# A change to a kernel

A Trainium2 kernel in Tile for eight cores. Each change is traced through the code before it is run; then its result is given, and at the end why.

## The reference

~~~python
import numpy as np
import jax
import jax.numpy as jnp
def _softmax(x, axis=-1):
    return jax.nn.softmax(x, axis=axis)
def _gelu(x):
    return jax.nn.gelu(x, approximate=True)
def _silu(x):
    return jax.nn.silu(x)
def _sigmoid(x):
    return jax.nn.sigmoid(x)
def _layernorm(x, axis=-1, eps=1e-05):
    m = jnp.mean(x, axis=axis, keepdims=True)
    v = jnp.var(x, axis=axis, keepdims=True)
    return (x - m) / jnp.sqrt(v + eps)
def _scatter_add(tgt, idx, src, axis=0):
    return tgt.at[idx].add(src)
def _segment_sum(src, seg, n):
    return jax.ops.segment_sum(src, seg, n)
kernel_name = 'mk_adaln_d1_jaxref_r8_7e01bd'
def setup_float32(seed: int=0):
    np.random.seed(seed)
    _w = jnp.asarray
    def _L0_attn_setup():
        import jax, jax.numpy as jnp
        import numpy as np
        import math
        EMBED_DIM = 256
        NUM_HEADS = 16
        HEAD_DIM = EMBED_DIM // NUM_HEADS
        BATCH = 4
        SEQ = 256
        key = jax.random.key(0)
        ks = jax.random.split(key, 5)
        scale_qkv = 1.0 / math.sqrt(EMBED_DIM)
        x = jax.random.normal(ks[0], (BATCH, SEQ, EMBED_DIM), dtype=jnp.float32)
        w_qkv = jax.random.normal(ks[1], (3 * EMBED_DIM, EMBED_DIM), dtype=jnp.float32) * scale_qkv
        b_qkv = jnp.zeros((3 * EMBED_DIM,), dtype=jnp.float32)
        w_o = jax.random.normal(ks[2], (EMBED_DIM, EMBED_DIM), dtype=jnp.float32) * scale_qkv
        b_o = jnp.zeros((EMBED_DIM,), dtype=jnp.float32)
        return {'x': x, 'w_qkv': w_qkv, 'b_qkv': b_qkv, 'w_o': w_o, 'b_o': b_o}
    _L0_attn_in = _L0_attn_setup()
    def _L0_ffn_setup():
        import jax, jax.numpy as jnp
        import numpy as np
        TOP_P = 0.9
        S, B, H, I, E = (256, 4, 256, 512, 8)
        def _top_p_weights(probs, top_p):
            order = jnp.argsort(-probs, axis=-1)
            sp = jnp.take_along_axis(probs, order, axis=-1)
            cum = jnp.cumsum(sp, axis=-1)
            exceed = cum > top_p
            first_idx = jnp.argmax(exceed, axis=-1)
            first = jnp.arange(probs.shape[-1])[None, :] == first_idx[:, None]
            keep = ~exceed | first
            kept = jnp.where(keep, sp, 0.0)
            t_idx = jnp.arange(probs.shape[0])[:, None]
            return jnp.zeros_like(probs).at[t_idx, order].set(kept)
        key = jax.random.key(0)
        ks = jax.random.split(key, 5)
        scale = 0.02
        return {'hidden_states': jax.random.normal(ks[0], (S, B, H), dtype=jnp.float32), 'router_w': jax.random.normal(ks[1], (E, H), dtype=jnp.float32) * scale, 'gate_w': jax.random.normal(ks[2], (E, I, H), dtype=jnp.float32) * scale, 'up_w': jax.random.normal(ks[3], (E, I, H), dtype=jnp.float32) * scale, 'down_w': jax.random.normal(ks[4], (E, H, I), dtype=jnp.float32) * scale}
    _L0_ffn_in = _L0_ffn_setup()
    _L0_c = _w((lambda *s: np.random.randn(*s).astype(np.float32) * 0.05)(16, 256))
    _L0_wmod = _w((lambda *s: np.random.randn(*s).astype(np.float32) * 0.05)(256, 6 * 256) * 256 ** (-0.5))
    _d = {'L0_attn_x': _L0_attn_in['x'], 'L0_attn_w_qkv': _L0_attn_in['w_qkv'], 'L0_attn_b_qkv': _L0_attn_in['b_qkv'], 'L0_attn_w_o': _L0_attn_in['w_o'], 'L0_attn_b_o': _L0_attn_in['b_o'], 'L0_ffn_router_w': _L0_ffn_in['router_w'], 'L0_ffn_gate_w': _L0_ffn_in['gate_w'], 'L0_ffn_up_w': _L0_ffn_in['up_w'], 'L0_ffn_down_w': _L0_ffn_in['down_w'], 'L0_c': _L0_c, 'L0_wmod': _L0_wmod}
    _x0 = _d['L0_attn_x']
    _d['L0_attn_x'] = jax.random.normal(jax.random.fold_in(jax.random.key(0), 1), (16, 256, 256), dtype=_x0.dtype)
    del _x0
    return _d
def reference_float32(L0_attn_x, L0_attn_w_qkv, L0_attn_b_qkv, L0_attn_w_o, L0_attn_b_o, L0_ffn_router_w, L0_ffn_gate_w, L0_ffn_up_w, L0_ffn_down_w, L0_c, L0_wmod):
    def _L0_attn_ref(x, w_qkv, b_qkv, w_o, b_o):
        import jax, jax.numpy as jnp
        import numpy as np
        import math
        EMBED_DIM = 256
        NUM_HEADS = 16
        HEAD_DIM = EMBED_DIM // NUM_HEADS
        BATCH = 4
        SEQ = 256
        B, S, D = x.shape
        qkv = jnp.einsum('bsd,ed->bse', x, w_qkv) + b_qkv
        qkv = qkv.reshape(B, S, 3, NUM_HEADS, HEAD_DIM)
        qkv = jnp.transpose(qkv, (2, 0, 3, 1, 4))
        q, k, v = (qkv[0], qkv[1], qkv[2])
        scores = jnp.einsum('bhqd,bhkd->bhqk', q, k) / math.sqrt(HEAD_DIM)
        probs = jax.nn.softmax(scores, axis=-1)
        out = jnp.einsum('bhqk,bhkd->bhqd', probs, v)
        out = jnp.transpose(out, (0, 2, 1, 3)).reshape(B, S, D)
        return jnp.einsum('bsd,ed->bse', out, w_o) + b_o
    def _L0_ffn_ref(hidden_states, router_w, gate_w, up_w, down_w):
        import jax, jax.numpy as jnp
        import numpy as np
        TOP_P = 0.9
        S, B, H, I, E = (256, 4, 256, 512, 8)
        def _top_p_weights(probs, top_p):
            order = jnp.argsort(-probs, axis=-1)
            sp = jnp.take_along_axis(probs, order, axis=-1)
            cum = jnp.cumsum(sp, axis=-1)
            exceed = cum > top_p
            first_idx = jnp.argmax(exceed, axis=-1)
            first = jnp.arange(probs.shape[-1])[None, :] == first_idx[:, None]
            keep = ~exceed | first
            kept = jnp.where(keep, sp, 0.0)
            t_idx = jnp.arange(probs.shape[0])[:, None]
            return jnp.zeros_like(probs).at[t_idx, order].set(kept)
        s, b, h = hidden_states.shape
        x = hidden_states.reshape(-1, h)
        probs = jax.nn.softmax(x @ router_w.T, axis=-1)
        w = _top_p_weights(probs, TOP_P)
        out = jnp.zeros_like(x)
        n_exp = router_w.shape[0]
        for e in range(n_exp):
            g = jax.nn.silu(x @ gate_w[e].T)
            u = x @ up_w[e].T
            y = g * u @ down_w[e].T
            out = out + y * w[:, e:e + 1]
        return out.reshape(s, b, h)
    x = L0_attn_x
    mod = (_silu(L0_c) @ L0_wmod).reshape(L0_c.shape[0], 6, 1, -1)
    sa, ca, ga, sb, cb, gb = (mod[:, 0], mod[:, 1], mod[:, 2], mod[:, 3], mod[:, 4], mod[:, 5])
    ga = (2 * (ga >= 0) - 1) * jnp.maximum(jnp.abs(ga), 0.25)
    gb = (2 * (gb >= 0) - 1) * jnp.maximum(jnp.abs(gb), 0.25)
    h = _layernorm(x, axis=-1) * (1 + ca) + sa
    x = x + ga * _L0_attn_ref(h, L0_attn_w_qkv, L0_attn_b_qkv, L0_attn_w_o, L0_attn_b_o)
    h = _layernorm(x, axis=-1) * (1 + cb) + sb
    x = x + gb * _L0_ffn_ref(h, L0_ffn_router_w, L0_ffn_gate_w, L0_ffn_up_w, L0_ffn_down_w)
    return x
_drawn_inputs = setup_float32
def setup_float32(seed=0):
    import zlib
    import numpy as np
    out = dict(_drawn_inputs(seed))
    spreads = {'L0_attn_b_qkv': (0.0, 0.324), 'L0_attn_b_o': (0.0, 0.315)}
    factors = {'L0_ffn_router_w': 8.0, 'L0_ffn_gate_w': 8.0, 'L0_ffn_up_w': 8.0, 'L0_ffn_down_w': 8.0}
    for name, (base, spread) in spreads.items():
        noise = np.random.default_rng([zlib.crc32(name.encode()), seed]).standard_normal(out[name].shape)
        drawn = base * np.exp(spread * noise) if base else spread * noise
        out[name] = jnp.asarray(drawn.astype(out[name].dtype))
    for name, factor in factors.items():
        out[name] = (out[name] * factor).astype(out[name].dtype)
    return out
def setup_inputs():
    return {k: jnp.asarray(v).astype(jnp.bfloat16) for k, v in setup_float32(0).items()}
def reference(**inputs):
    out = reference_float32(**{k: v.astype(jnp.float32) for k, v in inputs.items()})
    return jax.tree.map(lambda v: v.astype(jnp.bfloat16), out)
~~~

## The kernel

This version passes the check below.

~~~python
from concourse import mybir
from concourse.masks import make_identity, make_upper_triangular
BF = mybir.dt.bfloat16
F32 = mybir.dt.float32
I32 = mybir.dt.int32
ACT = mybir.ActivationFunctionType
ALU = mybir.AluOpType
X = mybir.AxisListType.X
P = 128
E = 8
EULER = 2.718281828459045
def input_shard_spec():
    rows = ("core_a", "core_b", "hbm")
    return {"L0_attn_x": (rows, None, None), "L0_c": (rows, None)}
def kernel(tc, ins, outs):
    nc = tc.nc
    V, S, G, T, SY = nc.vector, nc.scalar, nc.gpsimd, nc.tensor, nc.sync
    x, c = ins["L0_attn_x"], ins["L0_c"]
    wqkv, bqkv = ins["L0_attn_w_qkv"], ins["L0_attn_b_qkv"]
    wo, bo = ins["L0_attn_w_o"], ins["L0_attn_b_o"]
    rw, gw, uw, dw = (ins["L0_ffn_router_w"], ins["L0_ffn_gate_w"], ins["L0_ffn_up_w"], ins["L0_ffn_down_w"])
    wmod = ins["L0_wmod"]
    out = outs[0]
    with (
        tc.sbuf_pool(name="const", bufs=1) as cp,
        tc.sbuf_pool(name="work", bufs=2) as wp,
        tc.psum_pool(name="ps", bufs=2) as pp,
    ):
        def ps(tag, dt=F32):
            return pp.tile([P, 512 if dt == F32 else 1024], dt, name=f"ps{tag}" + ("" if dt == F32 else "h"), tag=tag, bufs={"A": 4, "B": 2, "C": 2}[tag])
        x_sb = cp.tile([P, 4, 256], BF, name="x_sb")
        xv = x[:, :, :].rearrange("b (n p) d -> p (b n) d", p=P)
        SY.dma_start(out=x_sb[:, 0:2, :], in_=xv[:, 0:2, :])
        cT = cp.tile([P, 2, 2], BF, name="cT")
        S.dma_start(out=cT[:].rearrange("p b k -> p (b k)"), in_=c[:, :].rearrange("b (k p) -> p (b k)", p=P), allow_slow_non_contiguous=True)
        wm = [cp.tile([P, 2, 512], BF, name=f"wm{i}") for i in range(3)]
        wmv = wmod[:, :].rearrange("(k p) m -> p k m", p=P)
        S.dma_start(out=wm[0][:], in_=wmv[:, :, 0:512])
        SY.dma_start(out=x_sb[:, 2:4, :], in_=xv[:, 2:4, :])
        S.preload_act_table(ACT.Silu)
        wT = cp.tile([P, 2, 768], BF, name="wT")
        SY.dma_start_transpose(out=wT[:], in_=wqkv[:, :])
        rows = cp.tile([12, P], BF, name="rows")
        V.memset(rows[:], 0.0)
        G.dma_start(out=rows[0:8, :].rearrange("n (j r) -> n j r", r=32)[:, :, 0:16], in_=bqkv[0:512].rearrange("(n j r) -> n j r", n=8, j=4))
        G.dma_start(out=rows[8:10, :], in_=bqkv[512:768].rearrange("(n p) -> n p", p=P))
        G.dma_start(out=rows[10:12, :], in_=bo[:].rearrange("(n p) -> n p", p=P))
        rw_n = cp.tile([8, 256], BF, name="rw_n")
        SY.dma_start(out=rw_n[:], in_=rw[:, :])
        wo_n = cp.tile([P, 2, 256], BF, name="wo_n")
        SY.dma_start(out=wo_n[:], in_=wo[:, :].rearrange("(k p) d -> p k d", p=P))
        for i in range(1, 3):
            S.dma_start(out=wm[i][:], in_=wmv[:, :, 512 * i : 512 * i + 512])
        gT, uT, dT = [], [], []
        for e in range(E):
            for lst, nm, src, shp in ((gT, "g", gw, [P, 2, 512]), (uT, "u", uw, [P, 2, 512]), (dT, "d", dw, [P, 4, 256])):
                t = cp.tile(shp, BF, name=f"{nm}T{e}")
                SY.dma_start_transpose(out=t[:], in_=src[e])
                lst.append(t)
        dz = cp.tile([P, 512], BF, name="dz")
        V.memset(dz[:], 0.0)
        def warm(n):
            pz = ps("B")
            for _ in range(n):
                T.matmul(pz[:], lhsT=dz[:, 0:P], rhs=dz[:], start=True, stop=True)
        warm(8)
        mhalf = cp.tile([P, 4], F32, name="mhalf")
        V.memset(mhalf[:], -0.5)
        wqk = cp.tile([P, 2, 2, 16, 32], BF, name="wqk")
        V.memset(wqk[:], 0.0)
        ident = cp.tile([P, P], BF, name="ident")
        make_identity(nc, ident[:])
        upper = cp.tile([P, P], BF, name="upper")
        make_upper_triangular(nc, upper[:])
        io32 = cp.tile([P, P], I32, name="io32")
        G.iota(io32[:], [[1, P]], base=1, channel_multiplier=0)
        vp = [cp.tile([P, 2, 16, 17], BF, name=f"vp{b}") for b in range(2)]
        for b in range(2):
            V.memset(vp[b][:, :, :, 16:17], 1.0)
        identf = cp.tile([P, P], F32, name="identf")
        onesq = cp.tile([P, P], BF, name="onesq")
        iota1 = cp.tile([P, P], BF, name="iota1")
        tri = cp.tile([P, 8, 8], F32, name="tri")
        one16 = cp.tile([P, 1], F32, name="one16")
        V.memset(tri[:], 0.0)
        eul = cp.tile([P, 16], F32, name="eul")
        V.memset(eul[:], EULER)
        V.memset(onesq[:], 1.0)
        for e in range(1, 8):
            V.memset(tri[:, e, 0:e], 1e-30)
        scf = cp.tile([P, 2, 2], F32, name="scf")
        sch = cp.tile([P, 2, 2], BF, name="sch")
        scl = cp.tile([P, 2, 2], BF, name="scl")
        S.activation(scf[:], cT[:], ACT.Silu)
        S.preload_act_table(ACT.Exp)
        parts = [(k, s) for k in range(2) for s in (sch, scl)]
        def mod_part(i):
            pm = ps("C")
            for m in range(4):
                for n, (k, sc) in enumerate(parts):
                    T.matmul(pm[:, 2 * m : 2 * m + 2], lhsT=wm[i][:, k, 128 * m : 128 * m + 128], rhs=sc[:, :, k], start=n == 0, stop=n == 3)
            md = cp.tile([P, 2, 2, 2], F32, name=f"mod{i}")
            V.tensor_copy(md[:], pm[:, 0:8].rearrange("p (w k b) -> p w k b", w=2, k=2))
            return md[:, 0], md[:, 1]
        c1 = cp.tile([P, 2, 2], F32, name="c1")
        gab = cp.tile([P, 2, 2, 2], F32, name="gab")
        gaa = cp.tile([P, 2, 2, 2], F32, name="gaa")
        gas = cp.tile([P, 2, 2, 2], F32, name="gas")
        ga = gab[:, 0]
        bcol = cp.tile([P, 4, 2, 2], F32, name="bcol")
        bhl = cp.tile([P, 2, 4, 2, 2], BF, name="bhl")
        bc = cp.tile([P, 4, 2, 256], F32, name="bc")
        def mod_rest():
            ga_r, sb = mod_part(1)
            cb, gb_r = mod_part(2)
            for i, src in enumerate((ga_r, gb_r)):
                V.scalar_tensor_tensor(gaa[:, i], src, -1.0, src, ALU.mult, ALU.max)
                V.tensor_scalar(gas[:, i], src, 0.0, 2.0, ALU.is_ge, ALU.mult)
            V.tensor_scalar(gaa[:], gaa[:], 0.25, None, ALU.max)
            V.scalar_tensor_tensor(gab[:], gas[:], -1.0, gaa[:], ALU.add, ALU.mult)
            V.tensor_scalar(bcol[:, 0], cb, 1.0, None, ALU.add)
            V.tensor_copy(bcol[:, 1], sb)
            V.reciprocal(bcol[:, 2], gab[:, 1])
            V.tensor_copy(bcol[:, 3], gab[:, 1])
            V.tensor_copy(bhl[:, 0], bcol[:])
            V.tensor_tensor(bhl[:, 1], bcol[:], bhl[:, 0], ALU.subtract)
        def mod_rows():
            for n in range(4):
                pg = ps("C")
                for b in range(2):
                    for k in range(2):
                        o = 256 * b + 128 * k
                        for hl in range(2):
                            T.matmul(pg[:, o : o + 128], lhsT=bhl[:, hl, n, k, b : b + 1].to_broadcast([P, P]), rhs=ident[:], start=hl == 0, stop=hl == 1)
                V.tensor_copy(bc[:, n], pg[:].rearrange("p (b d) -> p b d", b=2))
        def pad_weights():
            for w in range(2):
                for k in range(2):
                    V.tensor_copy(wqk[:, w, k, :, 0:16], wT[:, k, 256 * w : 256 * w + 256].rearrange("p (h r) -> p h r", r=16))
        cols = cp.tile([P, 12], BF, name="cols")
        qkb = cp.tile([P, 2, 4], F32, name="qkb")
        bog = cp.tile([P, 2, 2], BF, name="bog")
        rT = cp.tile([P, 2, 8], BF, name="rT")
        woT = [cp.tile([P, 2, 256], BF, name=f"woT{b}") for b in range(2)]
        def bias_columns():
            V.tensor_reduce(one16[:], ident[:, 16:P:32], X, ALU.add)
            pt = ps("C", BF)
            T.transpose(pt[:, 0:12], rows[:], ident[0:12, 0:12])
            V.tensor_copy(qkb[:, 0], pt[:, 0:4])
            V.tensor_scalar(qkb[:, 1], pt[:, 4:8], one16[:], None, ALU.add)
            V.tensor_copy(cols[:], pt[:, 0:12])
        def out_weights():
            for b in range(2):
                wog = wp.tile([P, 2, 256], BF, name="wog")
                for k in range(2):
                    V.tensor_scalar(wog[:, k, :], wo_n[:, k, :], ga[:, k, b : b + 1], None, ALU.mult)
                pt = ps("C", BF)
                for t in range(2):
                    for k in range(2):
                        T.transpose(pt[:, 256 * t + 128 * k : 256 * t + 128 * k + 128], wog[:, k, 128 * t : 128 * t + 128], ident[:])
                V.tensor_copy(woT[b][:], pt[:, 0:512].rearrange("p (t e) -> p t e", t=2))
            pb = ps("C")
            for b in range(2):
                for m in range(2):
                    for k in range(2):
                        T.matmul(pb[:, 2 * m + b : 2 * m + b + 1], lhsT=woT[b][:, k, 128 * m : 128 * m + 128], rhs=cols[:, 8 + k : 9 + k], start=k == 0, stop=k == 1)
            bg = wp.tile([P, 2, 2], F32, name="bg")
            V.tensor_tensor(bg[:], ga, cols[:, 10:12].unsqueeze(2).to_broadcast([P, 2, 2]), ALU.mult)
            V.tensor_tensor(bog[:], bg[:], pb[:, 0:4].rearrange("p (m b) -> p m b", m=2), ALU.add)
            pr = ps("C", BF)
            for k in range(2):
                T.transpose(pr[:, 8 * k : 8 * k + 8], rw_n[:, 128 * k : 128 * k + 128], ident[0:8, 0:8])
            V.tensor_copy(rT[:], pr[:, 0:16].rearrange("p (k e) -> p k e", k=2))
        def rstd(mv, n, nm):
            rs = wp.tile([P, n], F32, name=f"rs{nm}")
            V.tensor_scalar(rs[:], mv[:, :, 1], 1e-5, None, ALU.add)
            G.tensor_tensor(rs[:], rs[:], mhalf[:, 0:n], ALU.pow)
            return rs
        hT = cp.tile([P, 2, 2, 256], BF, name="hT")
        mv1 = cp.tile([P, 4, 2], F32, name="mv1")
        hn1 = [cp.tile([P, 2, 256], BF, name=f"hn1{b}") for b in range(2)]
        def norm1():
            st = wp.tile([P, 4, 6], F32, name="st1")
            for n in range(4):
                V.bn_stats(st[:, n, :], x_sb[:, n, :])
            for n in range(4):
                V.bn_aggr(mv1[:, n, :], st[:, n, :])
            rs = rstd(mv1, 4, "a")
            V.tensor_copy(sch[:], scf[:])
            V.tensor_tensor(scl[:], scf[:], sch[:], ALU.subtract)
            nb = wp.tile([P, 4], F32, name="nb")
            V.scalar_tensor_tensor(nb[:], mv1[:, :, 0], -1.0, rs[:], ALU.mult, ALU.mult)
            for n in range(4):
                dst = hn1[n // 2][:, n % 2, :]
                if n % 2 == 1:
                    S.activation(dst, x_sb[:, n, :], ACT.Identity, bias=nb[:, n : n + 1], scale=rs[:, n : n + 1])
                else:
                    V.tensor_scalar(dst, x_sb[:, n, :], mv1[:, n, 0:1], rs[:, n : n + 1], ALU.subtract, ALU.mult)
        def modulate1(b):
            pt = ps("C", BF)
            for k in range(2):
                for i in range(2):
                    T.transpose(pt[:, 256 * k + 128 * i : 256 * k + 128 * i + 128], hn1[b][:, i, 128 * k : 128 * k + 128], ident[:])
            for k in range(2):
                src = pt[:, 256 * k : 256 * k + 256]
                if k == 0:
                    S.activation(hT[:, k, b, :], src, ACT.Identity, bias=sa[:, k, b : b + 1], scale=c1[:, k, b : b + 1])
                else:
                    V.tensor_scalar(hT[:, k, b, :], src, c1[:, k, b : b + 1], sa[:, k, b : b + 1], ALU.mult, ALU.add)
        qT, kT = (cp.tile([P, 4, 2, 256], BF, name=f"qk{w}") for w in range(2))
        def proj_qk(t):
            for w, o in enumerate((qT, kT)):
                pq = ps("C")
                for k in range(2):
                    T.matmul(pq[:], lhsT=wqk[:, w, k, 4 * t : 4 * t + 4, :], rhs=hT[:, k, :, :], start=k == 0, stop=k == 1)
                dst, src = o[:, t], pq[:].rearrange("p (b q) -> p b q", b=2)
                if w == 0 or t > 1:
                    V.tensor_scalar(dst, src, qkb[:, w, t : t + 1], None, ALU.add)
                else:
                    S.activation(dst, src, ACT.Identity, bias=qkb[:, w, t : t + 1])
        def proj_v(b):
            pv = ps("C")
            for i in range(2):
                for k in range(2):
                    T.matmul(pv[:, 256 * i : 256 * i + 256], lhsT=hT[:, k, b, 128 * i : 128 * i + 128], rhs=wT[:, k, 512:768], start=k == 0, stop=k == 1)
            V.tensor_copy(vp[b][:, :, :, 0:16], pv[:].rearrange("p (i h r) -> p i h r", i=2, r=16))
        class Group:
            pass
        def attend(G_, q):
            g = G_.g
            po = [ps("B") for b in range(2)]
            pts = []
            def weigh(h):
                for b in range(2):
                    for kt in range(2):
                        T.matmul(po[b][:, 17 * h : 17 * h + 17], lhsT=pts[h][:, b, kt, :], rhs=vp[b][:, kt, h, :], start=kt == 0, stop=kt == 1, skip_group_check=True)
            for h2 in range(0, 16, 2):
                t = h2 // 4
                scs = [ps("A") for n in range(2)]
                for b in range(2):
                    for kt in range(2):
                        for n in range(2):
                            r = slice(32 * ((h2 + n) % 4), 32 * ((h2 + n) % 4) + 32)
                            T.matmul(scs[n][:, 256 * b + 128 * kt : 256 * b + 128 * kt + 128], lhsT=kT[r, t, b, 128 * kt : 128 * kt + 128], rhs=q[r, t, b, 128 * g : 128 * g + 128], start=True, stop=True)
                for n in range(2):
                    pT = wp.tile([P, 2, 2, P], BF, name="pT", tag=f"pT{h2 + n}", bufs=2)
                    S.activation(pT[:], scs[n][:].rearrange("p (b k q) -> p b k q", b=2, k=2), ACT.Exp, scale=0.25)
                    pts.append(pT)
                if h2 >= 4:
                    weigh(h2 - 4)
                    weigh(h2 - 3)
                yield
            for h in range(12, 16):
                weigh(h)
            G_.o = wp.tile([P, 2, 16, 16], BF, name="on")
            G_.rc = cp.tile([P, 2, 16], F32, name=f"rc{g}")
            for b in range(2):
                pov = po[b][:, 0:272].rearrange("p (h r) -> p h r", r=17)
                V.reciprocal(G_.rc[:, b, :], pov[:, :, 16])
                V.tensor_tensor(G_.o[:, b], pov[:, :, 0:16], G_.rc[:, b, :].unsqueeze(2).to_broadcast([P, 16, 16]), ALU.mult)
        def chain(G_):
            g = G_.g
            pt = ps("C", BF)
            for i in range(2):
                for k in range(2):
                    T.transpose(pt[:, 256 * k + 128 * i : 256 * k + 128 * i + 128], G_.o[:, i, 8 * k : 8 * k + 8, :], ident[:])
            oT = wp.tile([P, 2, 256], BF, name="oT")
            V.tensor_copy(oT[:], pt[:, 0:512].rearrange("p (k q) -> p k q", k=2))
            yield
            po = ps("C")
            for i in range(2):
                T.matmul(po[:, 256 * i : 256 * i + 256], lhsT=ident[:], rhs=x_sb[:, 2 * i + g, :], start=True, stop=False, skip_group_check=True)
                for k in range(2):
                    o = 256 * i + 128 * k
                    T.matmul(po[:, o : o + 128], lhsT=bog[:, k, i : i + 1].to_broadcast([P, P]), rhs=ident[:], start=False, stop=False, skip_group_check=True)
                for k in range(2):
                    T.matmul(po[:, 256 * i : 256 * i + 256], lhsT=oT[:, k, 128 * i : 128 * i + 128], rhs=woT[i][:, k, :], start=False, stop=k == 1, skip_group_check=True)
            x1 = po[:].rearrange("p (i d) -> p i d", i=2)
            yield
            st = wp.tile([P, 2, 6], F32, name="st")
            mv = wp.tile([P, 2, 2], F32, name="mv")
            for i in range(2):
                V.bn_stats(st[:, i, :], x1[:, i, :])
                V.bn_aggr(mv[:, i, :], st[:, i, :])
            rs = rstd(mv, 2, "f")
            yield
            hc = wp.tile([P, 2, 256], F32, name="hc")
            G_.h2 = cp.tile([P, 2, 256], BF, name=f"h2{g}", bufs=1)
            for i in range(2):
                V.scalar_tensor_tensor(hc[:, i, :], x1[:, i, :], mv[:, i, 0:1], c1b[:, i, :], ALU.subtract, ALU.mult)
            for i in range(2):
                V.scalar_tensor_tensor(G_.h2[:, i, :], hc[:, i, :], rs[:, i : i + 1], sbb[:, i, :], ALU.mult, ALU.add)
            G_.xg = cp.tile([P, 2, 256], F32, name=f"xg{g}")
            V.tensor_tensor(G_.xg[:], x1, rgb, ALU.mult)
            yield
            pt = ps("C", BF)
            for i in range(2):
                for k in range(2):
                    T.transpose(pt[:, 256 * k + 128 * i : 256 * k + 128 * i + 128], G_.h2[:, i, 128 * k : 128 * k + 128], ident[:])
            h2T = wp.tile([P, 2, 256], BF, name="h2T")
            V.tensor_copy(h2T[:], pt[:, 0:512].rearrange("p (k q) -> p k q", k=2))
            pl = ps("C")
            for i in range(2):
                for k in range(2):
                    T.matmul(pl[:, 8 * i : 8 * i + 8], lhsT=h2T[:, k, 128 * i : 128 * i + 128], rhs=rT[:, k, :], start=k == 0, stop=k == 1)
            yield
            lg = pl[:, 0:16].rearrange("p (i e) -> p i e", i=2)
            mx = wp.tile([P, 2], F32, name="mx")
            pe = wp.tile([P, 2, 8], F32, name="pe")
            z = wp.tile([P, 2], F32, name="z")
            z9 = wp.tile([P, 2], F32, name="z9")
            q = wp.tile([P, 2, 8, 8], F32, name="cmpq")
            sx = wp.tile([P, 2, 8], F32, name="sx")
            G_.mask = cp.tile([P, 2, 8], BF, name=f"mask{g}")
            G_.w = cp.tile([P, 2, 8], F32, name=f"w{g}")
            V.tensor_reduce(mx[:], lg, X, ALU.max)
            V.tensor_tensor(pe[:], lg, mx[:].unsqueeze(2).to_broadcast([P, 2, 8]), ALU.subtract)
            if g == 0:
                S.activation(pe[:], pe[:], ACT.Exp)
            else:
                G.tensor_tensor(pe[:].rearrange("p i e -> p (i e)"), eul[:], pe[:].rearrange("p i e -> p (i e)"), ALU.pow)
            pj = pe[:].unsqueeze(2).to_broadcast([P, 2, 8, 8])
            pi = pe[:].unsqueeze(3).to_broadcast([P, 2, 8, 8])
            V.tensor_tensor(q[:], pj, pi, ALU.subtract)
            V.tensor_tensor(q[:], q[:], tri[:].unsqueeze(1).to_broadcast([P, 2, 8, 8]), ALU.add)
            for i in range(2):
                V.scalar_tensor_tensor(q[:, i], q[:, i], 0.0, pj[:, i], ALU.is_gt, ALU.mult)
            V.tensor_reduce(sx[:], q[:], X, ALU.add)
            V.tensor_reduce(z[:], pe[:], X, ALU.add)
            V.tensor_scalar(z9[:], z[:], 0.9, None, ALU.mult)
            V.tensor_tensor(G_.mask[:], sx[:], z9[:].unsqueeze(2).to_broadcast([P, 2, 8]), ALU.is_le)
            yield
            pc = ps("C")
            T.matmul(pc[:, 0:16], lhsT=upper[:], rhs=G_.mask[:].rearrange("p i e -> p (i e)"), start=True, stop=False, skip_group_check=True)
            T.matmul(pc[:, 8:16], lhsT=onesq[:], rhs=G_.mask[:, 0, :], start=False, stop=True, skip_group_check=True)
            G_.pos = cp.tile([P, 2, 8], F32, name=f"pos{g}")
            V.tensor_tensor(G_.pos[:], pc[:, 0:16].rearrange("p (i e) -> p i e", i=2), G_.mask[:], ALU.mult)
            V.reciprocal(z[:], z[:])
            V.tensor_tensor(G_.w[:], pe[:], z[:].unsqueeze(2).to_broadcast([P, 2, 8]), ALU.mult)
            V.tensor_tensor(G_.w[:], G_.w[:], G_.mask[:], ALU.mult)
            yield
        def dispatch(G_):
            g = G_.g
            sel = wp.tile([P, 2, E, P], BF, name="sel")
            G_.hg = cp.tile([P, 2, E, P], BF, name=f"hg{g}")
            for e in range(E):
                for i in range(2):
                    V.tensor_scalar(sel[:, i, e, :], iota1[:], G_.pos[:, i, e : e + 1], None, ALU.is_equal)
                if e % 4 == 3:
                    for k in range(2):
                        pg = ps("C")
                        for i in range(2):
                            T.matmul(pg[:], lhsT=G_.h2[:, i, 128 * k : 128 * k + 128], rhs=sel[:, i, e - 3 : e + 1, :], start=i == 0, stop=i == 1)
                        dst, src = G_.hg[:, k, e - 3 : e + 1, :], pg[:].rearrange("p (e s) -> p e s", e=4)
                        if k == 0:
                            S.copy(dst, src)
                        else:
                            V.tensor_copy(dst, src)
                    yield
            whl = wp.tile([P, 2, 2, 8], BF, name="whl")
            V.tensor_copy(whl[:, :, 0, :], G_.w[:])
            V.tensor_tensor(whl[:, :, 1, :], G_.w[:], whl[:, :, 0, :], ALU.subtract)
            pw = ps("C")
            for e in range(E):
                n = 0
                for i in range(2):
                    for hl in range(2):
                        T.matmul(pw[:, e : e + 1], lhsT=sel[:, i, e, :], rhs=whl[:, i, hl, e : e + 1], start=n == 0, stop=n == 3)
                        n += 1
            G_.ws = cp.tile([P, E], F32, name=f"ws{g}")
            V.tensor_copy(G_.ws[:], pw[:, 0:E])
            yield
            G_.selT = cp.tile([P, E, 2, P], BF, name=f"selT{g}")
            for e2 in range(2):
                pt = ps("C", BF)
                for n in range(8):
                    e, i = 4 * e2 + n // 2, n % 2
                    T.transpose(pt[:, 128 * n : 128 * n + 128], sel[:, i, e, :], ident[:])
                V.tensor_copy(G_.selT[:, 4 * e2 : 4 * e2 + 4], pt[:].rearrange("p (e i q) -> p e i q", e=4, i=2))
                yield
        def ffn(G_):
            acc = ps("B")
            T.matmul(acc[:], lhsT=identf[:], rhs=G_.xg[:].rearrange("p i d -> p (i d)"), start=True, stop=False, skip_group_check=True)
            hs = [None] * E
            def up(e):
                pgu = []
                for wt in (gT[e], uT[e]):
                    pg = ps("A")
                    for m in range(4):
                        for k in range(2):
                            T.matmul(pg[:, 128 * m : 128 * m + 128], lhsT=wt[:, k, 128 * m : 128 * m + 128], rhs=G_.hg[:, k, e, :], start=k == 0, stop=k == 1)
                    pgu.append(pg)
                sg = wp.tile([P, 512], BF, name="sg", bufs=3)
                hs[e] = wp.tile([P, 512], BF, name="hh", bufs=3)
                S.activation(sg[:], pgu[0][:], ACT.Silu)
                V.tensor_tensor(hs[e][:], sg[:], pgu[1][:], ALU.mult)
            def down(e):
                po = ps("A")
                for m in range(4):
                    T.matmul(po[:, 0:256], lhsT=hs[e][:, 128 * m : 128 * m + 128], rhs=dT[e][:, m, :], start=m == 0, stop=m == 3)
                y = wp.tile([P, 256], BF, name="y", bufs=3)
                S.activation(y[:], po[:, 0:256], ACT.Identity, scale=G_.ws[:, e : e + 1])
                for i in range(2):
                    T.matmul(acc[:, 256 * i : 256 * i + 256], lhsT=G_.selT[:, e, i, :], rhs=y[:], start=False, stop=e == E - 1 and i == 1, skip_group_check=True)
            for e in range(E):
                up(e)
                if e >= 1:
                    down(e - 1)
                yield
            down(E - 1)
            G_.out = cp.tile([P, 2, 256], BF, name=f"mine{G_.g}")
            V.tensor_tensor(G_.out[:], acc[:].rearrange("p (i d) -> p i d", i=2), gbb, ALU.mult)
        def consts():
            V.tensor_copy(identf[:], ident[:])
            V.tensor_copy(iota1[:], io32[:])
        def run(*gens):
            live = list(gens)
            while live:
                for it in list(live):
                    if next(it, live) is live:
                        live.remove(it)
        def seq(*gens):
            for it in gens:
                yield from it
        groups = [Group(), Group()]
        for g, G_ in enumerate(groups):
            G_.g = g
        norm1()
        sa, ca = mod_part(0)
        V.tensor_scalar(c1[:], ca, 1.0, None, ALU.add)
        warm(3)
        bias_columns()
        pad_weights()
        modulate1(0)
        modulate1(1)
        proj_qk(0)
        def setup():
            proj_v(0)
            proj_v(1)
            yield
            proj_qk(1)
            yield
            proj_qk(2)
            yield
            yield
            proj_qk(3)
            yield
            mod_rest()
            yield
            mod_rows()
            yield
            out_weights()
            consts()
        run(attend(groups[0], qT), setup())
        c1b, sbb, rgb, gbb = (bc[:, n] for n in range(4))
        run(seq(chain(groups[0]), dispatch(groups[0]), ffn(groups[0])), seq(attend(groups[1], qT), chain(groups[1]), dispatch(groups[1])))
        run(ffn(groups[1]))
        ov = out[:, :, :].rearrange("(r b) (g p) d -> g p r b d", r=8, p=P)
        for g, G_ in enumerate(groups):
            every = cp.tile([P, 8, 512], BF, name=f"every{g}")
            with tc.collective(replica_groups=[list(range(8))], shared_outs=[every[:]], sems=1) as cc:
                (recv,) = cc.sems
                inc = cc.remote_dma_broadcast_einops(every[:], G_.out[:].rearrange("p n d -> p (n d)"), remote_sem=recv, repeat="R p f -> S p R f")
                cc.wait_inc(recv, inc, acquire=[every[:]])
            for r in range(8):
                (SY if r % 2 == 0 else S).dma_start(out=ov[g, :, r], in_=every[:, r, :].rearrange("p (n d) -> p n d", n=2))
~~~

## The check

Each version is built for the chip and then run in the instruction-level simulator with its race detector on. The run must end, and the outputs must be finite and agree with the reference within bounds. A version can fail by a data race, a semaphore race, a deadlock, NaN or inf, wrong values, a read of memory that it has not written, or a refusal by the build. The simulator fills memory that was never written with NaN and refuses most reads of bytes that still belong to an earlier tile. Tile gives a tile its slot at its first write; tiles of one tag take their slots in the order in which the code first writes them, while other ready work may be reordered; a deadlock over slots is found when the kernel is built.

## Change 1, to the kernel above

~~~diff
--- before.py
+++ after.py
@@ -40,11 +40,9 @@
         S.preload_act_table(ACT.Silu)
         wT = cp.tile([P, 2, 768], BF, name="wT")
         SY.dma_start_transpose(out=wT[:], in_=wqkv[:, :])
-        rows = cp.tile([12, P], BF, name="rows")
-        V.memset(rows[:], 0.0)
-        G.dma_start(out=rows[0:8, :].rearrange("n (j r) -> n j r", r=32)[:, :, 0:16], in_=bqkv[0:512].rearrange("(n j r) -> n j r", n=8, j=4))
-        G.dma_start(out=rows[8:10, :], in_=bqkv[512:768].rearrange("(n p) -> n p", p=P))
-        G.dma_start(out=rows[10:12, :], in_=bo[:].rearrange("(n p) -> n p", p=P))
+        rows = cp.tile([8, P], BF, name="rows")
+        G.dma_start(out=rows[0:6, :], in_=bqkv[:].rearrange("(n p) -> n p", p=P))
+        G.dma_start(out=rows[6:8, :], in_=bo[:].rearrange("(n p) -> n p", p=P))
         rw_n = cp.tile([8, 256], BF, name="rw_n")
         SY.dma_start(out=rw_n[:], in_=rw[:, :])
         wo_n = cp.tile([P, 2, 256], BF, name="wo_n")
@@ -63,11 +61,9 @@
             pz = ps("B")
             for _ in range(n):
                 T.matmul(pz[:], lhsT=dz[:, 0:P], rhs=dz[:], start=True, stop=True)
-        warm(8)
+        warm(7)
         mhalf = cp.tile([P, 4], F32, name="mhalf")
         V.memset(mhalf[:], -0.5)
-        wqk = cp.tile([P, 2, 2, 16, 32], BF, name="wqk")
-        V.memset(wqk[:], 0.0)
         ident = cp.tile([P, P], BF, name="ident")
         make_identity(nc, ident[:])
         upper = cp.tile([P, P], BF, name="upper")
@@ -81,11 +77,16 @@
         onesq = cp.tile([P, P], BF, name="onesq")
         iota1 = cp.tile([P, P], BF, name="iota1")
         tri = cp.tile([P, 8, 8], F32, name="tri")
-        one16 = cp.tile([P, 1], F32, name="one16")
+        half = cp.tile([P, 2], F32, name="half")
+        iv = ident[:].rearrange("p (j n r) -> p n j r", n=2, r=16)
         V.memset(tri[:], 0.0)
         eul = cp.tile([P, 16], F32, name="eul")
         V.memset(eul[:], EULER)
         V.memset(onesq[:], 1.0)
+        hm = cp.tile([P, 2, 4], F32, name="hm")
+        for n in range(2):
+            V.tensor_reduce(hm[:, n, :], iv[:, n], X, ALU.add)
+        V.tensor_reduce(half[:], hm[:], X, ALU.add)
         for e in range(1, 8):
             V.memset(tri[:, e, 0:e], 1e-30)
         scf = cp.tile([P, 2, 2], F32, name="scf")
@@ -133,22 +134,20 @@
                         for hl in range(2):
                             T.matmul(pg[:, o : o + 128], lhsT=bhl[:, hl, n, k, b : b + 1].to_broadcast([P, P]), rhs=ident[:], start=hl == 0, stop=hl == 1)
                 V.tensor_copy(bc[:, n], pg[:].rearrange("p (b d) -> p b d", b=2))
-        def pad_weights():
-            for w in range(2):
-                for k in range(2):
-                    V.tensor_copy(wqk[:, w, k, :, 0:16], wT[:, k, 256 * w : 256 * w + 256].rearrange("p (h r) -> p h r", r=16))
-        cols = cp.tile([P, 12], BF, name="cols")
-        qkb = cp.tile([P, 2, 4], F32, name="qkb")
+        cols = cp.tile([P, 8], BF, name="cols")
+        kb = cp.tile([P, 2], F32, name="kb")
+        qb = cp.tile([P, 2], F32, name="qb")
+        qbm = cp.tile([P, 2, 2], F32, name="qbm")
         bog = cp.tile([P, 2, 2], BF, name="bog")
         rT = cp.tile([P, 2, 8], BF, name="rT")
         woT = [cp.tile([P, 2, 256], BF, name=f"woT{b}") for b in range(2)]
         def bias_columns():
-            V.tensor_reduce(one16[:], ident[:, 16:P:32], X, ALU.add)
             pt = ps("C", BF)
-            T.transpose(pt[:, 0:12], rows[:], ident[0:12, 0:12])
-            V.tensor_copy(qkb[:, 0], pt[:, 0:4])
-            V.tensor_scalar(qkb[:, 1], pt[:, 4:8], one16[:], None, ALU.add)
-            V.tensor_copy(cols[:], pt[:, 0:12])
+            T.transpose(pt[:, 0:8], rows[:], ident[0:8, 0:8])
+            V.tensor_copy(cols[:], pt[:, 0:8])
+            V.tensor_copy(qb[:], cols[:, 0:2])
+            V.tensor_copy(kb[:], cols[:, 2:4])
+            V.tensor_tensor(qbm[:], qb[:].unsqueeze(1).to_broadcast([P, 2, 2]), half[:].unsqueeze(2).to_broadcast([P, 2, 2]), ALU.mult)
         def out_weights():
             for b in range(2):
                 wog = wp.tile([P, 2, 256], BF, name="wog")
@@ -163,9 +162,9 @@
             for b in range(2):
                 for m in range(2):
                     for k in range(2):
-                        T.matmul(pb[:, 2 * m + b : 2 * m + b + 1], lhsT=woT[b][:, k, 128 * m : 128 * m + 128], rhs=cols[:, 8 + k : 9 + k], start=k == 0, stop=k == 1)
+                        T.matmul(pb[:, 2 * m + b : 2 * m + b + 1], lhsT=woT[b][:, k, 128 * m : 128 * m + 128], rhs=cols[:, 4 + k : 5 + k], start=k == 0, stop=k == 1)
             bg = wp.tile([P, 2, 2], F32, name="bg")
-            V.tensor_tensor(bg[:], ga, cols[:, 10:12].unsqueeze(2).to_broadcast([P, 2, 2]), ALU.mult)
+            V.tensor_tensor(bg[:], ga, cols[:, 6:8].unsqueeze(2).to_broadcast([P, 2, 2]), ALU.mult)
             V.tensor_tensor(bog[:], bg[:], pb[:, 0:4].rearrange("p (m b) -> p m b", m=2), ALU.add)
             pr = ps("C", BF)
             for k in range(2):
@@ -207,17 +206,17 @@
                     S.activation(hT[:, k, b, :], src, ACT.Identity, bias=sa[:, k, b : b + 1], scale=c1[:, k, b : b + 1])
                 else:
                     V.tensor_scalar(hT[:, k, b, :], src, c1[:, k, b : b + 1], sa[:, k, b : b + 1], ALU.mult, ALU.add)
-        qT, kT = (cp.tile([P, 4, 2, 256], BF, name=f"qk{w}") for w in range(2))
+        qT = cp.tile([P, 2, 2, 2, 256], BF, name="qT")
+        kT = cp.tile([P, 2, 2, 256], BF, name="kT")
         def proj_qk(t):
-            for w, o in enumerate((qT, kT)):
-                pq = ps("C")
-                for k in range(2):
-                    T.matmul(pq[:], lhsT=wqk[:, w, k, 4 * t : 4 * t + 4, :], rhs=hT[:, k, :, :], start=k == 0, stop=k == 1)
-                dst, src = o[:, t], pq[:].rearrange("p (b q) -> p b q", b=2)
-                if w == 0 or t > 1:
-                    V.tensor_scalar(dst, src, qkb[:, w, t : t + 1], None, ALU.add)
-                else:
-                    S.activation(dst, src, ACT.Identity, bias=qkb[:, w, t : t + 1])
+            pq, pk = ps("C"), ps("C")
+            for w, p_ in enumerate((pq, pk)):
+                for k in range(2):
+                    T.matmul(p_[:], lhsT=wT[:, k, 256 * w + 128 * t : 256 * w + 128 * t + 128], rhs=hT[:, k, :, :], start=k == 0, stop=k == 1)
+            pqv, pkv = (p_[:].rearrange("p (b q) -> p b q", b=2) for p_ in (pq, pk))
+            V.tensor_scalar(qT[:, 0, t], pqv, qb[:, t : t + 1], half[:, 0:1], ALU.add, ALU.mult)
+            S.activation(kT[:, t], pkv, ACT.Identity, bias=kb[:, t : t + 1])
+            V.tensor_scalar(qT[:, 1, t], pqv, qb[:, t : t + 1], half[:, 1:2], ALU.add, ALU.mult)
         def proj_v(b):
             pv = ps("C")
             for i in range(2):
@@ -226,31 +225,32 @@
             V.tensor_copy(vp[b][:, :, :, 0:16], pv[:].rearrange("p (i h r) -> p i h r", i=2, r=16))
         class Group:
             pass
-        def attend(G_, q):
+        def attend(G_):
             g = G_.g
             po = [ps("B") for b in range(2)]
-            pts = []
+            pts = {}
+            order = [(8 * t + 4 * jj + 2 * j + n) for t in range(2) for jj in range(2) for n in range(2) for j in range(2)]
             def weigh(h):
                 for b in range(2):
                     for kt in range(2):
                         T.matmul(po[b][:, 17 * h : 17 * h + 17], lhsT=pts[h][:, b, kt, :], rhs=vp[b][:, kt, h, :], start=kt == 0, stop=kt == 1, skip_group_check=True)
-            for h2 in range(0, 16, 2):
-                t = h2 // 4
-                scs = [ps("A") for n in range(2)]
+            for o in range(0, 16, 2):
+                heads = order[o : o + 2]
+                scs = [ps("A") for h in heads]
                 for b in range(2):
                     for kt in range(2):
-                        for n in range(2):
-                            r = slice(32 * ((h2 + n) % 4), 32 * ((h2 + n) % 4) + 32)
-                            T.matmul(scs[n][:, 256 * b + 128 * kt : 256 * b + 128 * kt + 128], lhsT=kT[r, t, b, 128 * kt : 128 * kt + 128], rhs=q[r, t, b, 128 * g : 128 * g + 128], start=True, stop=True)
-                for n in range(2):
-                    pT = wp.tile([P, 2, 2, P], BF, name="pT", tag=f"pT{h2 + n}", bufs=2)
-                    S.activation(pT[:], scs[n][:].rearrange("p (b k q) -> p b k q", b=2, k=2), ACT.Exp, scale=0.25)
-                    pts.append(pT)
-                if h2 >= 4:
-                    weigh(h2 - 4)
-                    weigh(h2 - 3)
+                        for h, sc in zip(heads, scs):
+                            t, j, n = h // 8, h % 8 // 2, h % 2
+                            r = slice(32 * j, 32 * j + 32)
+                            T.matmul(sc[:, 256 * b + 128 * kt : 256 * b + 128 * kt + 128], lhsT=kT[r, t, b, 128 * kt : 128 * kt + 128], rhs=qT[r, n, t, b, 128 * g : 128 * g + 128], start=True, stop=True)
+                for h, sc in zip(heads, scs):
+                    pts[h] = wp.tile([P, 2, 2, P], BF, name="pT", tag=f"pT{h}", bufs=2)
+                    S.activation(pts[h][:], sc[:].rearrange("p (b k q) -> p b k q", b=2, k=2), ACT.Exp, scale=0.25)
+                if o >= 4:
+                    for h in order[o - 4 : o - 2]:
+                        weigh(h)
                 yield
-            for h in range(12, 16):
+            for h in order[12:]:
                 weigh(h)
             G_.o = wp.tile([P, 2, 16, 16], BF, name="on")
             G_.rc = cp.tile([P, 2, 16], F32, name=f"rc{g}")
@@ -291,7 +291,9 @@
             for i in range(2):
                 V.scalar_tensor_tensor(G_.h2[:, i, :], hc[:, i, :], rs[:, i : i + 1], sbb[:, i, :], ALU.mult, ALU.add)
             G_.xg = cp.tile([P, 2, 256], F32, name=f"xg{g}")
-            V.tensor_tensor(G_.xg[:], x1, rgb, ALU.mult)
+            x1s = wp.tile([P, 2, 256], F32, name="x1s")
+            S.copy(x1s[:], x1)
+            G.tensor_tensor(G_.xg[:], x1s[:], rgb, ALU.mult)
             yield
             pt = ps("C", BF)
             for i in range(2):
@@ -317,6 +319,7 @@
             V.tensor_tensor(pe[:], lg, mx[:].unsqueeze(2).to_broadcast([P, 2, 8]), ALU.subtract)
             if g == 0:
                 S.activation(pe[:], pe[:], ACT.Exp)
+                S.preload_act_table(ACT.Silu)
             else:
                 G.tensor_tensor(pe[:].rearrange("p i e -> p (i e)"), eul[:], pe[:].rearrange("p i e -> p (i e)"), ALU.pow)
             pj = pe[:].unsqueeze(2).to_broadcast([P, 2, 8, 8])
@@ -346,16 +349,16 @@
             for e in range(E):
                 for i in range(2):
                     V.tensor_scalar(sel[:, i, e, :], iota1[:], G_.pos[:, i, e : e + 1], None, ALU.is_equal)
-                if e % 4 == 3:
+                if e % 2 == 1:
+                    pg = ps("C")
                     for k in range(2):
-                        pg = ps("C")
                         for i in range(2):
-                            T.matmul(pg[:], lhsT=G_.h2[:, i, 128 * k : 128 * k + 128], rhs=sel[:, i, e - 3 : e + 1, :], start=i == 0, stop=i == 1)
-                        dst, src = G_.hg[:, k, e - 3 : e + 1, :], pg[:].rearrange("p (e s) -> p e s", e=4)
-                        if k == 0:
-                            S.copy(dst, src)
-                        else:
-                            V.tensor_copy(dst, src)
+                            T.matmul(pg[:, 256 * k : 256 * k + 256], lhsT=G_.h2[:, i, 128 * k : 128 * k + 128], rhs=sel[:, i, e - 1 : e + 1, :], start=i == 0, stop=i == 1)
+                    dst, src = G_.hg[:, :, e - 1 : e + 1, :], pg[:].rearrange("p (k e s) -> p k e s", k=2, e=2)
+                    if e % 4 == 1:
+                        S.copy(dst, src)
+                    else:
+                        V.tensor_copy(dst, src)
                     yield
             whl = wp.tile([P, 2, 2, 8], BF, name="whl")
             V.tensor_copy(whl[:, :, 0, :], G_.w[:])
@@ -380,7 +383,6 @@
                 yield
         def ffn(G_):
             acc = ps("B")
-            T.matmul(acc[:], lhsT=identf[:], rhs=G_.xg[:].rearrange("p i d -> p (i d)"), start=True, stop=False, skip_group_check=True)
             hs = [None] * E
             def up(e):
                 pgu = []
@@ -401,7 +403,9 @@
                 y = wp.tile([P, 256], BF, name="y", bufs=3)
                 S.activation(y[:], po[:, 0:256], ACT.Identity, scale=G_.ws[:, e : e + 1])
                 for i in range(2):
-                    T.matmul(acc[:, 256 * i : 256 * i + 256], lhsT=G_.selT[:, e, i, :], rhs=y[:], start=False, stop=e == E - 1 and i == 1, skip_group_check=True)
+                    T.matmul(acc[:, 256 * i : 256 * i + 256], lhsT=G_.selT[:, e, i, :], rhs=y[:], start=e == 0, stop=e == E - 1, skip_group_check=True)
+                if e == 1:
+                    T.matmul(acc[:], lhsT=identf[:], rhs=G_.xg[:].rearrange("p i d -> p (i d)"), start=False, stop=False, skip_group_check=True)
             for e in range(E):
                 up(e)
                 if e >= 1:
@@ -428,9 +432,8 @@
         norm1()
         sa, ca = mod_part(0)
         V.tensor_scalar(c1[:], ca, 1.0, None, ALU.add)
-        warm(3)
+        warm(2)
         bias_columns()
-        pad_weights()
         modulate1(0)
         modulate1(1)
         proj_qk(0)
@@ -440,20 +443,15 @@
             yield
             proj_qk(1)
             yield
-            proj_qk(2)
-            yield
-            yield
-            proj_qk(3)
-            yield
+            consts()
             mod_rest()
             yield
             mod_rows()
             yield
             out_weights()
-            consts()
-        run(attend(groups[0], qT), setup())
+        run(attend(groups[0]), setup())
         c1b, sbb, rgb, gbb = (bc[:, n] for n in range(4))
-        run(seq(chain(groups[0]), dispatch(groups[0]), ffn(groups[0])), seq(attend(groups[1], qT), chain(groups[1]), dispatch(groups[1])))
+        run(seq(chain(groups[0]), dispatch(groups[0]), ffn(groups[0])), seq(attend(groups[1]), chain(groups[1]), dispatch(groups[1])))
         run(ffn(groups[1]))
         ov = out[:, :, :].rearrange("(r b) (g p) d -> g p r b d", r=8, p=P)
         for g, G_ in enumerate(groups):
~~~

### Trace

1. Hunks in order, no judgement.
 - `rows` goes from 12 to 8 partitions; its memset goes; two loads remain.
 - `warm(8)` becomes `warm(7)`; `wqk` goes.
 - `half`, `hm` and the view `iv` replace `one16`.
 - `pad_weights` goes; `cols` has 8 columns; `kb`, `qb`, `qbm` are new.
 - `out_weights` reads `cols` at 4+k and 6:8.
 - `qT` is [P,2,2,2,256], `kT` is [P,2,2,256]; `proj_qk` has t = 0, 1 and uses two C tiles.
 - `attend` visits heads by `order`, with row slices of 32·j.
 - `chain` copies x1 to `x1s` on ScalarE and forms `xg` on GpSimd; one Silu preload is added.
 - `dispatch` works on expert pairs, one C tile a pair.
 - `ffn` moves the identity matmul into `down(1)` and changes the start flags on `acc` (tag B).
 - `consts()` moves earlier; `warm(3)` becomes `warm(2)`.

2. Are all bytes of `rows` written? 768/128 = 6 rows land in `rows[0:6]` and 256/128 = 2 in `rows[6:8]`, so all 8×128 elements have a writer without the memset. The transpose uses `ident[0:8, 0:8]` and gives columns 0:2 q, 2:4 k, 4:6 v, 6:8 output bias. `cols[:, 4 + k : 5 + k]` and `cols[:, 6:8]` match that.

3. Is `half` right and written before use? `make_identity` precedes the reduces. `iv[:, n]` is [P,4,16]; the X reduction gives [P,4] in `hm[:, n, :]`, and the second gives `half` [P,2]. Partition p has a 1 in column (p//16)%2: partition 5 gives n=0, partition 20 gives n=1. The values are exact. `qbm` is written from `qb` and `half`, and no printed line reads it.

4. Do projections and heads agree? For t=1, `wT[:, k, 128:256]` is q heads 8..15 at 16 partitions each. Head 13: t=1, j=5//2=2, n=1, rows 64:96. Its channels sit at partitions 16·5=80..95, inside that slice, where `half[:, 1]` is 1. Head 12 at 64..79 is zeroed in `qT[:, 1]`, so the 32-row contraction yields head 13 alone, whatever `kT` holds beside it. Bias is added before the mask, which is the order required. Both scalars are [P,1] F32, so the shared dtype rule holds.

5. Does `order` cover every head, and do row tiles collide in a bank? First trips give (0,2), (1,3), (4,6), (5,7); the last is (13,15). All 16 appear once. A pair lies in different row tiles, as 0 and 2 use rows 0:32 and 32:64, and each head of a pair has its own A tile from `zip(heads, scs)`, so the two row tiles of a pair do not share a bank. `weigh` at o=4 reads `pts` of `order[0:2]`, already written; at o=14 it does `order[10:12]`, and `order[12:]` follows.

6. Is GpSimd given PSUM? x1 is in PSUM, but `S.copy(x1s[:], x1)` moves it first, and `G.tensor_tensor` reads `x1s` and `bc[:, 2]`, both SBUF. `rgb` is filled in `mod_rows` before `chain`. Legal.

7. Can C slots (2) lock? `proj_qk` writes both tiles and each has its own readers without a further C tile. In chain(1), `po` is kept over two yields while dispatch(0) writes one C tile per round (`pg`, then `pw`); the other slot turns over through its own copy, and the readers of x1 (`bn_stats`, `hc`, `S.copy`) need no C slot. The `pt`/`pl` pair of one step fits two slots. For B, `acc` of group 0 is first written after chain(0) (7 yields) and dispatch(0) (4+1+2 = 7 yields), while attend(1) ends after 8, so both its `po` tiles have been read by code that precedes. No cycle is visible.

8. The paired `pg` in `dispatch`: k=0 runs i=0 start, i=1 stop on columns 0:256, then k=1 runs start, stop on 256:512. The second start clears the first half's bits, but that half is already complete. `hg[:, :, e-1:e+1, :]` has shape [P,2,2,128], equal to the view. Closed.

9. Now `acc`, one [P,512] F32 tile = 2048 bytes = one whole bank. The old code opened it once over all 512 columns with `start=True`. The new line is `T.matmul(acc[:, 256 * i : 256 * i + 256], ..., start=e == 0, stop=e == E - 1, skip_group_check=True)`. Do the two halves, both open from e=0 to e=7, tolerate two starts? The Trainium skill (PSUM page) says a `first_mm` matmul clears the written-bits of the whole 2 KiB bank on the quadrants it writes, not only of its columns, and that a matmul without it overwrites where the bit is clear.

10. By hand, all 128 partitions written each time:
 - e=0, i=0: start; bits of 0:511 cleared; columns 0:255 = y0 part, bits set.
 - e=0, i=1: start; bits of 0:511 cleared again; columns 256:511 = y0 part, bits set. Columns 0:255 keep data but with clear bits.
 - e=1, i=0: no start; columns 0:255 clear, so y1 overwrites y0 and sets the bits.
 - e=1, i=1: bits set; y0+y1.
 - e=1, `identf` over 512 columns: all bits set; adds `xg` to both halves.
 - e=4 and e=7: every bit set; plain adds.
 The i=0 half ends as xg + y1 + ... + y7, with expert 0 missing; the i=1 half is complete.

11. Could another order save it? The four matmuls are on TensorE, where PSUM writes land in issue order. If e=1, i=0 came before the second start, its sum would be exposed to the e=2 overwrite, a larger loss. No memset or later start intervenes. `skip_group_check=True` on these lines points to no refusal of the overlapping groups.

12. Is the loss large enough to see? Half i=0 is every token of the core's first batch entry, in both groups. Expert weights have deviation 0.02·8 = 0.16, so over 256 channels gate and up values are near 2.5, and the sum over 512 makes expert outputs of order ten before the router weight. Any token routed to expert 0 loses a finite term of order one or more, scaled by |gb| ≥ 0.25. Nothing turns NaN, since the products that overwrite those bytes are finite.

13. Remaining: removing `wqk` (4096 bytes) and shrinking `kT` by 2048 offset `x1s` (2×2048) and the small tiles. The Silu preload between Exps can cost table loads; the Trainium skill says the back end places a load before each activation that needs one.

14. Weighing: masking, bank use, slots and operand legality close. The second start on the bank of `acc` is met on every schedule and drops expert 0 from one of the two batch entries per core. The forecast is a run that ends with finite but wrong outputs.

Verdict before the run: it gives wrong values (chance of passing: 3 in 100).

### Result

The version gave wrong values.

~~~text
AssertionError: relative error 2.285444e-01 > 2e-2
assert 0.22854436303503342 < 0.02
~~~

## Trying a fix

Steps 9 and 10 found this. The relative error of 2.285444e-01 against the bound 2e-2 is the finite loss they predict from the second start on the bank of `acc`. One start must open the bank; `chain`, `weigh` and `dispatch` finish each region before restarting.

~~~diff
--- before.py
+++ after.py
@@ -404,5 +404,5 @@
                 S.activation(y[:], po[:, 0:256], ACT.Identity, scale=G_.ws[:, e : e + 1])
                 for i in range(2):
-                    T.matmul(acc[:, 256 * i : 256 * i + 256], lhsT=G_.selT[:, e, i, :], rhs=y[:], start=e == 0, stop=e == E - 1, skip_group_check=True)
+                    T.matmul(acc[:, 256 * i : 256 * i + 256], lhsT=G_.selT[:, e, i, :], rhs=y[:], start=e == 0 and i == 0, stop=e == E - 1 and i == 1, skip_group_check=True)
                 if e == 1:
                     T.matmul(acc[:], lhsT=identf[:], rhs=G_.xg[:].rearrange("p i d -> p (i d)"), start=False, stop=False, skip_group_check=True)
~~~

The i=0 start clears the whole bank; i=1 then overwrites columns 256:512 where the bits are clear, and every later product and `xg` adds. The risk would be i=1 issued ahead of i=0, but both write the same bank of one tile, `acc`, so code order should hold. Slots and space are unchanged. A smaller error elsewhere, hidden by the first, is possible but no line shows one. Chance of passing: 92 in 100.

The patched version passed the check.

The run confirms one opening start on `acc` is enough for the check; the patched version was not run on a chip. It cures the fault and gives up nothing of the change: the `xg` matmul stays in `down(1)`. The patch also narrows `stop` to i=1. No run tested that half alone, and the last-matmul flag has no observable effect on hardware. No other printed place needs mending.

## Why change 1 failed

The deciding rule is the Trainium skill's, on the PSUM page: a start clears the written-bits of the whole 2 KiB bank on the quadrants written, and a matmul without it overwrites where the bit is clear. Before the change a single 512-column identity matmul with `start=True` opened the bank, and the expert matmuls had `start=False`. A chip would lose the term too: the page gives this clearing as measured on trn2, with no error raised.

The trace in hindsight. Steps 9 and 10 decided it.

Step 11 has a slip: "exposed to the e=2 overwrite". In the order it supposes, the next matmul without a start onto columns 0:256 is the `identf` one at e=1. That one would overwrite y0 + y1 with `xg` and set the bits, so e=2 would add; the loss would still be larger, as the step says.

The patched version differs from the failing one only in the flags of one line, so the masking, the head order, the C and B slots and the extra Silu preload, weighed in steps 3 to 8 and 13, are settled for this check.

To carry over. When an accumulation's opening matmul is split into column halves of one PSUM bank, count the starts per bank and quadrant and follow the written-bits through the second round; a later start undoes an earlier half that is still accumulating.
